# A change to a kernel

A Trainium2 kernel in raw Bass. Each change is traced through the code before it is run; then its result is given, and at the end why.

## The inputs

From the reference program:

~~~python
kernel_name = 'mk_seq_preln_d2_jaxref_r8_9f075a'
~~~

The reference program's inputs, by name, type and shape:

~~~text
L0_attn_x: float32 [1, 1024, 512]
L0_attn_Wqkv: float32 [512, 384]
L0_attn_bqkv: float32 [384]
L0_attn_Wo: float32 [128, 512]
L0_attn_bo: float32 [512]
L0_ffn_w1: float32 [1792, 512]
L0_ffn_mean_w1: float32 [1792, 512]
L0_ffn_w2: float32 [512, 1792]
L0_ffn_mean_w2: float32 [512, 1792]
L0_ffn_w3: float32 [1792, 512]
L0_ffn_mean_w3: float32 [1792, 512]
L1_attn_q_a_w: float32 [512, 192]
L1_attn_q_a_norm_w: float32 [192]
L1_attn_q_b_w: float32 [192, 6144]
L1_attn_kv_a_w: float32 [512, 128]
L1_attn_kv_a_norm_w: float32 [64]
L1_attn_kv_b_w: float32 [64, 8192]
L1_attn_o_w: float32 [4096, 512]
L1_attn_idx_wq_w: float32 [512, 2048]
L1_attn_idx_wk_w: float32 [512, 128]
L1_attn_idx_weights_w: float32 [512, 16]
L1_ffn_lora_A: float32 [8, 16, 512]
L1_ffn_lora_B: float32 [8, 512, 16]
L1_ffn_W: float32 [512, 512]
L1_ffn_bias: float32 [512]
L1_ffn_lora_weights: float32 [8]
~~~

## The kernel

This version passes the check below. Parts that the changes do not touch are left out, as marked.

~~~python
from contextlib import ExitStack
import numpy as np
import concourse.bass as bass
from concourse import mybir
F32 = mybir.dt.float32
F32R = mybir.dt.float32r
BF16 = mybir.dt.bfloat16
I8 = mybir.dt.int8
ALU = mybir.AluOpType
ACT = mybir.ActivationFunctionType
AXX = mybir.AxisListType.X
P = 128
S = 1024
HID = 512
NT = S // P
NK = HID // P
D0 = 128
INTER = 1792
NI = INTER // P
HEADS, NOPE, ROPE, VD = 32, 128, 64, 128
QKD = NOPE + ROPE
QR, KR = 192, 64
IDXH, IDXD, TOPK = 16, 128, 128
PAIRS = HEADS // 2
LATW = QR + KR + ROPE + IDXH
LORA_N, LORA_R, LORA_SCALE = 8, 16, 2.0
EPS = 1e-5
BIG = 1.0e30
FUTURE = -3.0e38
# ... lines 30 to 39 stand in the diff
W2_FROM = NI // 2
TRI = [P * (t * (t + 1) // 2) for t in range(NT + 1)]
INDEX_TILES = ((1, 2, 3), (4, 5), (6, 7))
INDEX_COLS = ((P, 512), (512, 768), (768, 1024))
STEPS = 3 * IDXH
PAIR_AT = {24: 0, 28: 1, 32: 2, 34: 3, 37: 4, 39: 5, 42: 6, 44: 7}
LATER = len(PAIR_AT)
TAIL_ORDER = [(_step[0], int(_step[1:])) for _step in
              "P8 F0 F1 P9 F2 F3 P10 P11 M0 P12 L0 M1 P13 L1 M2 P14 L2 M3 P15 L3".split()]
TAIL_ACT = {8: "F0 F1", 9: "F2 F3", 11: "E0 E1", 12: "R0 E2", 13: "R1 E3", 14: "R2", 15: "R3"}
# ... lines 50 to 57 stand in the diff
    T20 T21 S2+ C0+ S3+ T22 T23 Q2+ C1+ T0+ Q3+ S4+ V3 T1+ S5+ S6+ C2+ S7+ T2+ T3+ C3+ Y0 T4+ Y1 T5+ Y2 S8+ T6+
    T7+ S9+ Y3"""
ACT_ORDER = """T10 T11 V0 T12 R0+ S11 S12 S13 T13 V1 T14 T15 S14 T16 T17 S15 T18 V2 T19 R1+ T20 T21 S0+ S1+ T22 W0 T23 S2+
    S3+ T0+ V3 T1+ R2+ W1 S4+ S5+ T2+ S6+ T3+ S7+ T4+ R3+ T5+ T6+ S8+ T7+ S9+ T8+ S10+ T9+"""
POOL_ORDER = """S8 S9 G0+ S10 S11 S12 R0+ G1+ S13 S14 S15 R1+ S0+ S1+ W0 S2+ G2+ S3+ W1 G3+ S4+ S5+ R2+ S6+ R3+ S7+"""
def steps(order, period):
    for step in order.split():
# ... lines 65 to 73 left out
NORM_ORDER = "T0 T1 T2 L0 T3 L1 L2 T4 T5 L3 T6 L4 T7 L5 L6 L7"
NORM_EVICT = "T0 T1 T2 L0 T3 L1 R T4 L2 T5 L3 T6 L4 T7 L5 L6 L7"
GROUPS = []
for _i in range(16):
    GROUPS.append([])
    for _c in range(1 if _i % NT < 4 else 2):
        GROUPS[_i].append((_c, sum(map(len, GROUPS))))
NG = sum(map(len, GROUPS))
GROUP = [(_i, _c, min(4, _i % NT + 1 - 4 * _c)) for _i in range(16) for _c, _g in GROUPS[_i]]
def build(nc, x_in, wqkv, bqkv, wo, bo, w1, m1, w2, m2, w3, m3, qa, qan, qb, kva, kvan, kvb, ow,
          iwq, iwk, iww, lA, lB, lW, lbias, lcoef, cos_q, sin_q, cos_k, sin_k, out,
          wq_d, wuvo_d, wfin_d):
    ctx = ExitStack()
    with ctx:
        def sem(name):
            return ctx.enter_context(nc.semaphore(name))
        def sbin(scope, name, shape, dt=F32):
            return scope.enter_context(nc.sbuf_tensor(name, shape, dt))
        def sb(name, shape, dt=F32):
            return sbin(ctx, name, shape, dt)
        x = sb("x", [P, NT * HID])
        xn_h = sb("xn_h", [P, NK, S], F32R)
        xn_l = sb("xn_l", [P, NK, S], F32R)
        ident = sb("ident", [P, P])
        ones = sb("ones", [P, P])
        stats = sb("stats", [P, NT * 6])
        mv = sb("mv", [P, NT, 2])
        rs_var = sb("rs_var", [P, 16])
        rs_sqrt = sb("rs_sqrt", [P, 16])
# ... lines 103 to 106 left out
        row_bc = sb("row_bc", [P, HID])
        n_scope = ExitStack()
        xn_t = sbin(n_scope, "xn_t", [P, 2, HID])
        n_scope.close()
        oT = sb("oT", [P, 2, HID], F32R)
        ps = ctx.enter_context(nc.psum_tensor("ps", [P, 8, 512], F32))
# ... lines 113 to 119 stand in the diff
        a_scope = ExitStack()
        qkT_h = sbin(a_scope, "qkT_h", [P, 2, S], F32R)
        qkT_l = sbin(a_scope, "qkT_l", [P, 2, S], F32R)
        v_h = sbin(a_scope, "v_h", [P, NT, D0], F32R)
        v_l = sbin(a_scope, "v_l", [P, NT, D0], F32R)
        bq_col = sbin(a_scope, "bq_col", [P, 2])
        bv_bc = sbin(a_scope, "bv_bc", [P, D0])
        wo_h = sbin(a_scope, "wo_h", [P, HID], F32R)
# ... lines 128 to 137 stand in the diff
        weff = sbin(f_scope, "weff", [P, 3, 512])
        wc = sbin(f_scope, "wc", [P, 2, 2, 2, 512], F32R)
        wc_h, wc_l = wc[:, :, 0], wc[:, :, 1]
        w2_h = sbin(f_scope, "w2_h", [P, 2, 512], F32R)
# ... lines 142 to 144 left out
        f_scope.close()
        xn1 = p0[:, 0:2, :].rearrange("p a s -> p (a s)").rearrange("p (t n) -> p t n", t=4)
        weff2 = (weff[:, 2, :], p0[:, 2, 0:512])
        w_scope.close()
        l_scope = ExitStack()
# ... lines 150 to 155 left out
        i_scope = ExitStack()
# ... lines 157 to 192 left out
        lW_sb = sbin(r_scope, "lW_sb", [P, NK, HID])
        wf0 = sbin(r_scope, "wf0", [P, HID])
        pr_even = sbin(r_scope, "pr_even", [P, 2, 512 + HID], F32R)
        pr_buf = (pr_even[:], pr_hl[:])
        wf = (wf0[:], lB_sb[:].rearrange("p k n -> p (k n)"))
        r_scope.close()
        i_scope.close()
        h_scope = ExitStack()
# ... lines 201 to 205 left out
        wuvo_h = sbin(h_scope, "wuvo_h", [P, 2, HID], F32R)
        wuvo_l = sbin(h_scope, "wuvo_l", [P, 2, HID], F32R)
# ... lines 208 to 216 left out
        wfin_h, wfin_l = (t[:].rearrange("p a s -> p (a s)").rearrange("p (k n) -> p k n", k=NK)
                          for t in (qc_h[0], qc_l[0]))
        h_scope.close()
# ... lines 220 to 232 stand in the diff
        ff_we, ff_tr, ff_hi, ff_lo = sems("ff_", "we tr hi lo")
        ff_we2, ff_tr2, ff_w2 = sems("ff_", "we2 tr2 w2")
        ff_gate, ff_up, ff_silu, ff_mul = sems("ff_", "gate up silu mul")
        fd_whi, fd_w, fd_hhi, fd_h, fd_mm, ff_y, ff_x = sems("fd_", "whi w hhi h mm y x")
        lt_ld, lt_w, lt_mm, lt_ev, lt_norm, lt_tr, lt_hi, lt_lo = sems("lt_", "ld w mm ev norm tr hi lo")
        lt_rot, lt_v = sems("lt_", "rot v")
        ik_ld, ik_w, ik_mm, ik_hi, ik_lo = sems("ik_", "ld w mm hi lo")
        ix_wh, ix_w, ix_q, ix_qhi, ix_qlo, ix_s, ix_r, ix_acc, ix_mask = sems("ix_", "wh w q qhi qlo s r acc mask")
        tk_max, tk_rep, tk_mask, tk_last = sems("tk_", "max rep mask last")
        pr_t, pr_tev, pr_mm, pr_out_w, pr_ev, pr_z, pr_sp = sems("pr_", "t tev mm out ev z sp")
        pr_ldq, pr_ldo = sems("pr_ldq", "0 1"), sems("pr_ldo", "0 1")
        pr_st = sems("pr_st", "0 1")
        pr_pe = sem("pr_pe")
        hd_ldq, hd_ldu = sems("hd_ldq", "0 1"), sems("hd_ldu", "0 1")
        hd_go, hd_wz, hd_q, hd_ev, hd_mc, hd_rc, hd_rot, hd_qhi, hd_qlo = sems("hd_", "go wz q ev mc rc rot qhi qlo")
        hd_s, hd_max, hd_exp, hd_rec, hd_p, hd_tr, hd_hi, hd_lo = sems("hd_", "s max exp rec p tr hi lo")
        hd_o, hd_ocp, hd_of, hd_ohi, hd_olo, hd_y, hd_x = sems("hd_", "o ocp of ohi olo y x")
        en_ld, en_tb, en_bt, en_mm, en_f, en_hi, en_lo, en_st = sems("en_", "ld tb bt mm f hi lo st")
        en_bias, en_y, en_o, en_c = sems("en_", "bias y o c")
        block = ctx.enter_context(nc.Block())
        def reach(e, signal, count):
            if count > 0:
                e.wait_ge(signal, count)
# ... lines 256 to 258 left out
        def f(ap):
            return ap.bitcast(F32)
        def mm3(pe, dst, lh, ll, rh, rl, start, stop):
            pe.matmul(dst, lh, rl, start=start, stop=False)
            pe.matmul(dst, ll, rh, start=False, stop=False)
            return pe.matmul(dst, lh, rh, start=False, stop=stop)
        def tile(t):
            return slice(t * P, (t + 1) * P)
        def xt(t):
            return x[:, t * HID:(t + 1) * HID]
        def two_banks(b, w=1024):
            return ps[:, b:b + 2, :].rearrange("p a n -> p (a n)")[:, 0:w]
        def index_tiles(step):
            phase, head = divmod(step, IDXH)
            tiles = INDEX_TILES[phase]
            first = IDXH * sum(map(len, INDEX_TILES[:phase])) + head * len(tiles)
# ... lines 275 to 288 left out
        def wt_chunk(chunk):
            m = min(chunk // NI, 2)
            return m, chunk - NI * m, 512 if m < 2 else 448
        def ring(chunk):
            slot, width = RING[chunk][0], wt_chunk(chunk)[2]
            return wring[:, slot, 0:width] if slot < 3 else row_bc[:, 0:width]
        def w2_chunk(g):
            return base[2][:].rearrange("p (c n) -> p c n", c=NK)[:, :, tile(g)]
        def norm_buf(l, t):
            return xn1[:, t % 4, :] if l == 1 else xn_t[:, t % 2, :]
        def norm_bank(l, t):
            return ps[:, t % 2 if l != 1 else t if t < 4 else 6 + t % 2, :]
        def h_chunk(g, half):
            return base[half][:, g * 512:(g + 1) * 512]
        def row(v, n, parts=P):
            return v.rearrange("(a n) -> a n", a=1).broadcast_to([parts, n])
# ... lines 305 to 318 stand in the diff
                rows, mrows = (a.rearrange("(c p) n -> p c n", p=P) for a in pairs[m])
                dst = base[m][:, s * width:(s + 1) * width]
                slot = ring(chunk)
                if m < 2:
                    ws, ms = rows[:, s, :], mrows[:, s, :]
                else:
# ... lines 325 to 336 stand in the diff
            for a, w, src in ((0, QR, qa), (QR, KR + ROPE, kva), (QR + KR + ROPE, IDXH, iww)):
                sp.dma_start(wlat_raw[:, :, a:a + w], src.rearrange("(k p) n -> p k n", p=P)).then_inc(lt_ld, 16)
            sp.wait_ge(ff_y, NT)
# ... lines 340 to 350 left out
            sp.dma_start(norm_bc[:, 0:QR], row(qan, QR)).then_inc(ld_l, 16)
            sp.dma_start(norm_bc[:, QR:QR + KR], row(kvan, KR)).then_inc(ld_l, 16)
            sp.dma_start(cosk[:], cos_k).then_inc(ld_l, 16)
            sp.dma_start(sink[:], sin_k).then_inc(ld_l, 16)
            sp.dma_start(cosq[:], cos_q).then_inc(ld_l, 16)
            sp.dma_start(sinq[:], sin_q).then_inc(ld_l, 16)
# ... lines 357 to 366 left out
            def load_final(part):
# ... lines 368 to 370 left out
                elif part < NK + LORA_N:
                    n = part - NK
                    sp.dma_start(lc_col[n * LORA_R:(n + 1) * LORA_R, :], row(lcoef[n:n + 1], 1, LORA_R)).then_inc(en_ld, 16)
# ... lines 374 to 386 left out
            def load_wq(pair):
                cols, slot = ds(pair * 256, 256), pair % 2
                for m, dst in enumerate((wq_h, wq_l)):
                    sp.dma_start(f(dst[:, slot, 0, :]), wq_d[m, 0:P, cols]).then_inc(hd_ldq[slot], 16)
                    sp.dma_start(f(dst[0:KR, slot, 1, :]), wq_d[m, P:QR, cols]).then_inc(hd_ldq[slot], 16)
                sp.dma_start(f(wq_h[KR:P, slot, 1, :]), wq_d[0, P:QR, cols]).then_inc(hd_ldq[slot], 16)
            def load_wuvo(pair):
                for m, dst in enumerate((wuvo_h, wuvo_l)):
                    sp.dma_start(f(dst[:, pair % 2, :]), wuvo_d[m, ds(pair * P, P), :]).then_inc(hd_ldu[pair % 2], 16)
# ... lines 396 to 437 left out
            for m, dst in enumerate((wfin_h, wfin_l)):
                sp.dma_start(f(dst).rearrange("p k n -> p (k n)"), wfin_d[m]).then_inc(ld_e, 16)
            sp.dma_start(row_bc[:], row(lbias, HID)).then_inc(ld_e, 16)
            meet(sp, 1)
            for t in range(NT):
                sp.wait_ge(en_o, t + 1)
                sp.dma_start(out[0, tile(t), :], xt(t)).then_inc(st_out, 16)
            sp.wait_ge(st_out, 16 * NT)
        @block.gpsimd
        def _(pool):
# ... lines 448 to 454 left out
            for chunk in range(WCHUNKS):
                m, s, width = wt_chunk(chunk)
                slot = ring(chunk)
                pool.wait_ge(ld_w[RING[chunk][0]], 32 * (RING[chunk][2] + 1))
                pool.tensor_tensor(slot, slot, base[m][:, s * width:(s + 1) * width], ALU.subtract).then_inc(wt_d, 1)
# ... lines 460 to 462 left out
            pool.tensor_tensor(wlat_l[:], wlat_raw[:], f(wlat_h[:]), ALU.subtract).then_inc(lt_w, 1)
# ... lines 464 to 466 left out
            pool.tensor_tensor(iwq_l[:, 1], iwq_raw[:, 2], f(iwq_h[:, 1]), ALU.subtract).then_inc(ik_w, 1)
# ... lines 468 to 471 left out
            def index_weights_lo(step):
                pool.wait_ge(ix_wh, step + 1)
                pool.tensor_tensor(iwq_l[:, step % 2], iwq_raw[:, step % 3], f(iwq_h[:, step % 2]),
                                   ALU.subtract).then_inc(ix_w, 1)
# ... lines 476 to 481 left out
            def index_lo(step):
                lo, hi = INDEX_COLS[step // IDXH]
                pool.wait_ge(ix_qhi, step + 1)
                pool.tensor_tensor(iqT_l[:, step % 2, 0:hi - lo], iq_f[:, step % 2, 0:hi - lo],
                                   f(iqT_h[:, step % 2, 0:hi - lo]), ALU.subtract).then_inc(ix_qlo, 1)
# ... lines 487 to 495 left out
            def lat_values():
# ... lines 497 to 502 left out
                pool.tensor_tensor(vt[:, :, 1], lv, f(vt[:, :, 0]), ALU.subtract).then_inc(lt_v, 1)
# ... lines 504 to 515 left out
            for step in range(STEPS):
# ... lines 517 to 522 left out
                if step == 1:
                    pool.wait_ge(lt_ev, NT)
                    pool.wait_ge(ld_l, 16 * 6)
# ... lines 526 to 546 left out
            def rotate_lo(p, i):
# ... lines 548 to 550 left out
                pool.tensor_tensor(qc_l[p % 2][:, h, c], rop[:, i % 2, 0, :], f(qc_h[p % 2][:, h, c]),
                                   ALU.subtract).then_inc(hd_qlo, 1)
            for kind, i in TAIL_ORDER:
                if kind == "P":
                    split_pair(i)
                elif kind == "F":
                    pool.wait_ge(en_hi, i + 1)
                    pool.tensor_tensor(wfin_l[:, i, :], wf[i % 2], f(wfin_h[:, i, :]), ALU.subtract).then_inc(en_lo, 1)
                elif kind == "M":
# ... lines 560 to 565 left out
                    pool.tensor_tensor(rop[:, i % 2, 0, :], rop[:, i % 2, 0, :], rop[:, i % 2, 1, :], ALU.subtract)\
# ... lines 567 to 569 left out
            def head_period(period):
                for kind, i, p in steps(POOL_ORDER, period):
                    if kind == "S":
                        w = (i % NT + 1) * P
                        pool.wait_ge(hd_rec, 8 * p + i // 2 + 1)
                        pool.tensor_scalar(pm[:, i % 4, 0:w], pm[:, i % 4, 0:w], smx[:, 32 + i:33 + i], 0.0,
                                           ALU.mult, ALU.add).then_inc(hd_p, 1)
# ... lines 577 to 580 left out
                    else:
                        c = slice(512 * i, 512 * i + 512)
                        pool.wait_ge(hd_ohi, 2 * p + i + 1)
                        pool.tensor_tensor(ol_l[:, p % 2, c], ol_f[:, i, :], f(ol_h[:, p % 2, c]), ALU.subtract)\
# ... lines 585 to 588 left out
            pool.wait_ge(ld_e, 48)
            for t in range(NT):
                pool.wait_ge(ln_xn, NT * 3 + t + 1)
                pool.tensor_tensor(xt(t), xt(t), row_bc[:], ALU.add).then_inc(en_bias, 1)
        @block.scalar
        def _(act):
# ... lines 595 to 601 stand in the diff
                act.activation(xn_h[:, :, tile(t)], norm_bank(l, t).rearrange("p (k s) -> p k s", k=NK),
                               COPY).then_inc(ln_hi, 1)
            chunks = list(range(WCHUNKS))
            def weight_chunk():
                chunk = chunks.pop(0)
                m, s, width = wt_chunk(chunk)
                slot = ring(chunk)
                act.wait_ge(wt_d, chunk + 1)
                act.activation(sgn[m][:, s * width:(s + 1) * width], slot, ACT.Sign)
# ... lines 611 to 629 stand in the diff
                act.activation(wc_h[:, g % 2, k, :], ps[:, 4 + k, :], COPY).then_inc(ff_hi, 1)
            def weight_down(g):
# ... lines 632 to 652 stand in the diff
                        sqrt(1, 4)
                        weight_hi(0, 0)
# ... lines 655 to 662 stand in the diff
            act.activation(table[:, 1:2], ones[:, 0:1], ACT.Silu)
            for t in range(4, NT):
                norm_hi(1, t)
            def gate_silu(g, half):
                act.wait_ge(ff_gate, 2 * g + half + 1)
                reach(act, ff_mul, 2 * (g - 1) + half + 1)
                act.activation(xn_t[:, half, :], ps[:, half, :], ACT.Silu).then_inc(ff_silu, 1)
            def down_hi(g):
                reach(act, fd_mm, g - 1)
                act.wait_ge(ff_w2, g + 1)
                act.activation(w2_h[:, g % 2, :].rearrange("p (c n) -> p c n", c=NK), w2_chunk(g), COPY)\
                    .then_inc(fd_whi, 1)
                for half in range(2):
                    act.wait_ge(ff_mul, 2 * g + half + 1)
                    act.activation(hT_h[:, g % 2, 512 * half:512 * half + 512], h_chunk(g, half), COPY)\
                        .then_inc(fd_hhi, 1)
            for g in range(NI):
                if g + 1 < NI:
# ... lines 681 to 683 left out
                if g + 1 < NI:
                    weight_hi(g + 1, 1)
                for _ in range(DOWN_CHUNKS.get(g, 0)):
                    weight_chunk()
# ... lines 688 to 695 left out
            def index_weights_hi(step):
# ... lines 697 to 700 left out
                act.activation(iwq_h[:, step % 2], iwq_raw[:, step % 3], COPY).then_inc(ix_wh, 1)
            for step in NORM_EVICT.split():
                t = int(step[1:] or 0)
                if step[0] == "T":
                    act.wait_ge(ln_tr, NT * 2 + t + 1)
                    act.activation(xn_h[:, :, tile(t)], ps[:, t % 2, :].rearrange("p (k s) -> p k s", k=NK),
                                   COPY).then_inc(ln_hi, 1)
                elif step[0] == "L":
                    act.wait_ge(lt_mm, t + 1)
                    act.activation(lat[:, t, :], ps[:, 2 + t % 4, 0:LATW], COPY).then_inc(lt_ev, 1)
# ... lines 711 to 713 left out
            for b in range(2):
                act.wait_ge(ik_mm, b + 1)
                act.activation(ikT_h[:, b * 512:(b + 1) * 512], ps[:, b, :], COPY).then_inc(ik_hi, 1)
            def lat_hi(t):
                act.wait_ge(lt_tr, t + 1)
                act.activation(latT_h[:, :, tile(t)], ps[:, 6 + t % 2, 0:3 * P].rearrange("p (k s) -> p k s", k=3),
                               COPY).then_inc(lt_hi, 1)
            def index_hi(step):
# ... lines 722 to 724 left out
                act.activation(iqT_h[:, step % 2, 0:hi - lo], ps[:, step % 2, 0:hi - lo], COPY).then_inc(ix_qhi, 1)
# ... lines 726 to 729 left out
            def pair_transposed(j):
# ... lines 731 to 733 left out
                act.activation(kvbT[:].rearrange("p a n -> p (a n)"), ps[:, bank, 0:4 * KR], COPY).then_inc(pr_tev, 1)
                act.wait_ge(pr_t, 2 * j + 2)
                act.activation(qbT[:].rearrange("p a n -> p (a n)"), ps[:, bank + 1, 0:2 * QR], COPY).then_inc(pr_tev, 1)
# ... lines 737 to 742 left out
            def pair_evict(j):
# ... lines 744 to 749 left out
                act.activation(pr_out[:, j % 2, 512:1024], ps[:, pair_bank(j) + 1, :], COPY).then_inc(pr_out_w, 1)
            def pair_hi(j):
                act.wait_ge(pr_out_w, j + 1)
                reach(act, pr_st[j % 2], 48 * (j // 2))
                act.activation(pr_buf[j % 2][:, 0, :], pr_out[:, j % 2, :], COPY).then_inc(pr_ev, 1)
# ... lines 755 to 775 left out
            def rotate_hi(p, i):
                h, n = divmod(i, 2)
                act.wait_ge(hd_rot, 4 * p + i + 1)
                act.activation(qc_h[p % 2][:, h, 512 * n:512 * n + 512], rop[:, i % 2, 0, :],
                               COPY).then_inc(hd_qhi, 1)
            def rotate_evict(i):
# ... lines 782 to 785 left out
                act.activation(rop[KR:P, i % 2, 1, :], ps[0:KR, i, :], COPY).then_inc(hd_ev, 1)
            def final_evict(k):
                act.wait_ge(en_mm, k + 1)
                reach(act, en_lo, k - 1)
                act.activation(wf[k % 2], ps[:, FINAL_BANKS[k], :], COPY).then_inc(en_f, 1)
                act.activation(wfin_h[:, k, :], ps[:, FINAL_BANKS[k], :], COPY).then_inc(en_hi, 1)
            act.wait_ge(en_ld, 16 * (2 + NK + LORA_N))
            act.activation(lc2_col[:], lc_col[:], COPY, scale=LORA_SCALE).then_inc(en_c, 1)
# ... lines 794 to 816 left out
            def head_period(period):
                for kind, i, p in steps(ACT_ORDER, period):
# ... lines 819 to 823 left out
                    elif kind == "T":
                        tq, c, nk = GROUP[i]
                        dst = pTa_h[:] if tq % NT < 4 else pTx_h
                        act.wait_ge(hd_tr, NG * p + i + 1)
                        act.activation(dst[:, 4 * c:4 * c + nk, tile(tq % 4)],
                                       ps[:, 4 + i % 2, 0:nk * P].rearrange("p (k s) -> p k s", k=nk),
                                       COPY).then_inc(hd_hi, 1)
                    elif kind == "V":
                        h, b = divmod(i, 2)
                        mine, other = slice(KR * h, KR * h + KR), slice(KR * (1 - h), KR * (1 - h) + KR)
                        act.wait_ge(hd_o, 4 * p + i + 1)
                        reach(act, hd_olo, 2 * (p - 1) + b + 1)
                        act.activation(ol_f[mine, b, :], ps[other, 6, :], COPY).then_inc(hd_ocp, 1)
                    elif kind == "W":
                        act.wait_ge(hd_of, 4 * p + i + 3)
                        reach(act, hd_y, 4 * p)
                        act.activation(ol_h[:, p % 2, 512 * i:512 * i + 512], ol_f[:, i, :], COPY).then_inc(hd_ohi, 1)
# ... lines 841 to 845 left out
            sqrt(6, NT)
            for t in range(NT):
                norm_hi(3, t)
        @block.vector
        def _(dve):
            def rsqrt(k, n, first=0):
# ... lines 852 to 860 stand in the diff
                dve.drain()
                dve.tensor_tensor(q, q, v, ALU.mult)
                dve.drain()
                dve.tensor_scalar(q, q, -0.5, 1.5, ALU.mult, ALU.add)
                dve.drain()
                dve.tensor_tensor(r, r, q, ALU.mult)
                dve.drain()
            def split(hi, lo, src):
                dve.tensor_copy(hi, src)
# ... lines 870 to 879 stand in the diff
                dve.tensor_scalar(rs_var[:, 0:NT], mv[:, :, 1], EPS, None, ALU.add)
                rsqrt(k, NT)
            def norm_lo(l, t):
                dve.wait_ge(ln_hi, NT * l + t + 1)
                dve.tensor_tensor(xn_l[:, :, tile(t)], norm_bank(l, t).rearrange("p (k s) -> p k s", k=NK),
                                  f(xn_h[:, :, tile(t)]), ALU.subtract).then_inc(ln_lo, 1)
            def norm_scale(l, t):
                if t >= (4 if l == 1 else 2):
                    dve.wait_ge(ln_tr, NT * l + t - (3 if l == 1 else 1))
                dve.tensor_scalar(norm_buf(l, t), xt(t), mv[:, t, 0:1], rs_out[:, t:t + 1],
                                  ALU.subtract, ALU.mult).then_inc(ln_xn, 1)
            def half_norm(k, first):
                dve.drain()
                for t in range(first, first + 4):
                    dve.bn_aggr(mv[:, t, :], stats[:, 6 * t:6 * t + 6])
# ... lines 895 to 931 stand in the diff
                dve.tensor_scalar(coef[:, m:m + 1], coef[:, m:m + 1], 1.0 / (INTER * HID), None, ALU.mult)
                dve.drain()
            def effective(s, k):
                dve.scalar_tensor_tensor(weff[:, k, :], sgn[k][:, ds(s * 512, 512)], coef[:, k:k + 1],
                                         base[k][:, ds(s * 512, 512)], ALU.mult, ALU.add).then_inc(ff_we, 1)
            def effective_down(s):
                reach(dve, ff_tr2, s - 1)
                sg, bs, dst = (a.rearrange("p (c n) -> p c n", c=NK) for a in (sgn[2][:], base[2][:], weff2[s % 2]))
                dve.scalar_tensor_tensor(dst, sg[:, :, ds(s * P, P)], coef[:, 2:3], bs[:, :, ds(s * P, P)],
                                         ALU.mult, ALU.add).then_inc(ff_we2, 1)
            def weight_lo(g, k):
                dve.wait_ge(ff_hi, 2 * g + k + 1)
                dve.tensor_tensor(wc_l[:, g % 2, k, :], ps[:, 4 + k, :], f(wc_h[:, g % 2, k, :]),
                                  ALU.subtract).then_inc(ff_lo, 1)
# ... lines 946 to 952 stand in the diff
                    effective(0, 0)
                    means(1, NI, 2 * NI)
                    effective(0, 1)
                    half_norm(1, 0)
                    for t in range(4):
                        norm_scale(1, t)
                    weight_lo(0, 0)
                    weight_lo(0, 1)
                if kind == "S":
# ... lines 962 to 964 left out
                    dve.tensor_scalar(sm0[:, NT + i:NT + i + 1], sm0[:, i:i + 1], -float(D0) ** -0.5, None, ALU.mult)\
                        .then_inc(at_max, 1)
                elif kind == "T":
                    for c in range(2):
                        dve.wait_ge(at_hi, 2 * i + c + 1)
                        dst = (slice(None), slice(4 * c, 4 * c + 4), tile(i % 4))
                        dve.tensor_tensor(pTx_l[dst], ps[:, 4 + c, :].rearrange("p (k s) -> p k s", k=4),
                                          f(pTx_h[dst]), ALU.subtract).then_inc(at_lo, 1)
                elif kind == "O":
                    dve.wait_ge(at_ohi, i + 1)
                    dve.tensor_tensor(oT[:, 1, :], ps[:, 6, :], f(oT[:, 0, :]), ALU.subtract).then_inc(at_ot, 1)
                    dve.reciprocal(sm0[:, 3 * NT + 4 * i:3 * NT + 4 * i + 4], sm0[:, 2 * NT + 4 * i:2 * NT + 4 * i + 4])
                    dve.drain()
                    if i == 1:
                        for t in range(4):
                            norm_lo(1, t)
                else:
                    dve.wait_ge(at_y, i + 1)
                    dve.scalar_tensor_tensor(xt(i), ps[:, 7 - i % 2, :], sm0[:, 3 * NT + i:3 * NT + i + 1], xt(i),
                                             ALU.mult, ALU.add).then_inc(at_x, 1)
# ... lines 985 to 996 left out
            def gate_mul(g, half):
                dve.wait_ge(ff_silu, 2 * g + half + 1)
                dve.wait_ge(ff_up, 2 * g + half + 1)
                dve.tensor_tensor(h_chunk(g, half), ps[:, 2 + half, :], xn_t[:, half, :], ALU.mult).then_inc(ff_mul, 1)
            def down_lo(g):
# ... lines 1002 to 1005 left out
                for half in range(2):
                    c = slice(512 * half, 512 * half + 512)
                    dve.wait_ge(fd_hhi, 2 * g + half + 1)
# ... lines 1009 to 1027 left out
            def down_add(i):
                dve.wait_ge(ff_y, i + 1)
                dve.tensor_tensor(xt(i), xt(i), ps[:, i, :], ALU.add).then_inc(ff_x, 1)
# ... lines 1031 to 1059 left out
            for b in range(2):
                c = slice(512 * b, 512 * b + 512)
                dve.wait_ge(ik_hi, b + 1)
                dve.tensor_tensor(ikT_l[:, c], ps[:, b, :], f(ikT_h[:, c]), ALU.subtract).then_inc(ik_lo, 1)
# ... lines 1064 to 1084 left out
            def lat_work(step):
# ... lines 1086 to 1089 left out
                elif step == 2:
                    lat_squares(QR, KR)
                    lat_means(1, KR)
                    dve.drain().then_inc(rs_v, 1)
                elif step == 4:
                    newton(5, 16)
                    dve.wait_ge(ld_l, 16 * 6)
# ... lines 1097 to 1102 left out
                elif LAT_AT <= step < LAT_AT + NT:
# ... lines 1104 to 1109 left out
                    dve.tensor_tensor(latT_h[KR:P, 1, tile(t)], src[KR:P, P:2 * P],
                                      f(latT_h[KR:P, 1, tile(t)]), ALU.subtract).then_inc(lt_lo, 1)
# ... lines 1112 to 1151 left out
            def output_add(i, bank, last):
                dve.tensor_tensor(xt(i), xt(i), ps[:, bank, :], ALU.add).then_inc(hd_x, 1)
# ... lines 1154 to 1156 left out
            def head_period(period):
                for kind, i, p in steps(DVE_ORDER, period):
# ... lines 1159 to 1172 left out
                    elif kind == "T":
# ... lines 1174 to 1177 left out
                        dve.tensor_tensor(dl[at], ps[:, 4 + i % 2, 0:nk * P].rearrange("p (k s) -> p k s", k=nk),
                                          f(dh[at]), ALU.subtract).then_inc(hd_lo, 1)
                    elif kind == "V":
# ... lines 1181 to 1183 left out
                        dve.tensor_tensor(ol_f[r, b, :], ps[r, 6, :], ol_f[r, b, :], ALU.add).then_inc(hd_of, 1)
# ... lines 1185 to 1196 left out
            norm_stats(3, 6)
            for t in range(NT + 2):
                if t < NT:
                    norm_scale(3, t)
                if 1 <= t <= NT:
                    norm_lo(3, t - 1)
                if t >= 2:
                    dve.wait_ge(en_bias, t - 1)
                    dve.wait_ge(en_y, t - 1)
                    dve.tensor_tensor(xt(t - 2), xt(t - 2), ps[:, 2 + (t + 1) % 2, :], ALU.add).then_inc(en_o, 1)
        @block.tensor
        def _(pe):
# ... lines 1209 to 1219 left out
            pe.wait_ge(at_w, 1)
            for u in range(4):
                m, n = divmod(u, 2)
                c = slice(512 * n, 512 * n + 512)
                for k in range(NK):
# ... lines 1225 to 1237 stand in the diff
                    pe.wait_ge(ff_lo, 2 * (g - 1) + k + 1)
                for c in range(NK):
                    last = pe.transpose(ps[:, 4 + k, tile(c)], weff[:, k, tile(c)], ident[:])
                last.then_inc(ff_tr, 1)
            def transposes_down(g):
                pe.wait_ge(ff_we2, g + 1)
                reach(pe, ff_w2, g - 1)
# ... lines 1245 to 1257 stand in the diff
                        last = mm3(pe, ps[:, 2 * (i % 2) + n, :], qkT_h[:, 0, tile(i)], qkT_l[:, 0, tile(i)],
                                   qkT_h[:, 1, c], qkT_l[:, 1, c], True, True)
                    last.then_inc(at_s, 1)
# ... lines 1261 to 1275 stand in the diff
                    for k in range(NT):
                        if i == 1 and k == 5:
                            transposes(0, 0)
                            transposes(0, 1)
                        last = mm3(pe, ps[:, 6, :], v_h[:, k, :], v_l[:, k, :], pTx_h[:, k, :], pTx_l[:, k, :],
                                   k == 0, k == NT - 1)
                    last.then_inc(at_o, 1)
                    if i == 1:
                        for t in range(4):
# ... lines 1285 to 1290 stand in the diff
                        True, True).then_inc(at_y, 1)
            def project(g, k, half, done):
                tokens = slice(512 * half, 512 * half + 512)
                pe.wait_ge(ff_lo, 2 * g + k + 1)
                if g == 0:
                    pe.wait_ge(ln_lo, NT + 4 * half + 4)
                if k == 0:
                    reach(pe, ff_silu, 2 * (g - 1) + half + 1)
                else:
                    reach(pe, ff_mul, 2 * (g - 1) + half + 1)
                for c in range(NK):
                    last = mm3(pe, ps[:, 2 * k + half, :], wc_h[:, g % 2, k, tile(c)], wc_l[:, g % 2, k, tile(c)],
                               xn_h[:, c, tokens], xn_l[:, c, tokens], c == 0, c == NK - 1)
# ... lines 1304 to 1312 left out
            for g in range(1, NI):
                for k, done in ((0, ff_gate), (1, ff_up)):
                    if g + 1 < NI:
# ... lines 1316 to 1330 left out
            for g in range(NI - 2):
                for i in DOWN_FIRST if g == 0 else range(NT):
                    if g == 0:
                        if i == 7:
                            pe.wait_ge(ff_w2, NI)
                        elif i < 4:
                            pe.wait_ge(ff_mul, 2 * (NI - 1) + i % 2 + 1)
                    last = down(g, i)
                last.then_inc(fd_mm, 1)
            for i in range(NT):
                down(NI - 2, i)
                down(NI - 1, i).then_inc(ff_y, 1)
# ... lines 1343 to 1383 left out
            def index_scores(step):
                par, first = step % 2, INDEX_COLS[step // IDXH][0]
# ... lines 1386 to 1485 left out
            def head_period(period):
                for kind, i, p in steps(PE_ORDER, period):
# ... lines 1488 to 1534 left out
                    elif kind == "Y":
                        half = 1 - p % 2
                        pe.wait_ge(hd_olo, 2 * p + half + 1)
# ... lines 1538 to 1556 left out
            for t in range(NT + 1):
                if t < NT:
                    norm_tile(3, t)
                if t:
                    if t == 1:
                        pe.wait_ge(ld_e, 48)
# ... lines 1563 to 1574 left out
def rope_tables():
# ... lines 1576 to 1579 left out
    ones, zero = np.ones((ROPE // 2, S), np.float32), np.zeros((ROPE // 2, S), np.float32)
# ... lines 1581 to 1584 left out
def kernel(**inputs):
# ... lines 1586 to 1589 left out
    for name, a in [(n, inputs[n]) for n in _INS] + list(rope_tables().items()):
        a = np.ascontiguousarray(a)
        arrays[f"in_{name}"] = a
        args.append(nc.dram_tensor(f"in_{name}", a.shape, F32, kind="ExternalInput").ap())
    args.append(nc.dram_tensor("out", (1, S, HID), F32, kind="ExternalOutput").ap())
    for name, shape in (("wq", (2, QR, PAIRS * 256)), ("wuvo", (2, PAIRS * P, HID)),
                        ("wfin", (2, P, NK * HID))):
        args.append(nc.dram_tensor(name, shape, F32).ap())
    build(nc, *args)
    return _run(nc, [arrays], core_ids=[0]).results[0]["out"]
~~~

## The check

Each version is built for the chip and then run in the instruction-level simulator with its race detector on. The run must end, and the outputs must be finite and agree with the reference within bounds. A version can fail by a data race, a semaphore race, a deadlock, NaN or inf, wrong values, a read of memory that it has not written, or a refusal by the build. The simulator fills memory that was never written with NaN and refuses most reads of bytes that still belong to an earlier tile.

## Change 1, to the kernel above

~~~diff
--- before.py
+++ after.py
@@ -30,10 +30,9 @@
 TAKEN = -3.3e38
 LIFT, SHRINK = 3.2e38, 1.0e-8
 WCHUNKS = 2 * NI + 16
-ROW_FREE = 9
 RING = []
 for _c in range(WCHUNKS):
-    _slot = _c % 3 if _c < ROW_FREE else (_c - ROW_FREE) % 4
+    _slot = _c % 4
     _users = [_n for _n in range(_c) if RING[_n][0] == _slot]
     RING.append((_slot, _users[-1] if _users else None, len(_users)))
 DOWN_CHUNKS = {0: 2, 1: 3, 2: 3, 3: 3, 4: 3, 5: 2}
@@ -50,8 +49,12 @@
 LAT_AT = 9
 def ds(start, size):
     return bass.ds(start, size)
-ATT_ORDER = [(_step[0], int(_step[1:])) for _step in
-             "S0 S1 S2 T0 S3 T1 S4 T2 S5 T3 S6 O0 T4 Y0 Y1 S7 Y2 T5 Y3 T6 T7 O1 Y4 Y5 Y6 Y7".split()]
+def items(order):
+    return [(step[0], int(step[1:])) for step in order.split()]
+ATT_PE = items("S0 S1 V0 V1 V2 V3 S2 V4 V5 V6 V7 T0 S3 T1 S4 T2 S5 T3 S6 O0 T4 S7 Y0 Y1 T5 Y2 T6 Y3 T7 O1 "
+               "Y4 Y5 Y6 Y7")
+ATT_ACT = items("S0 S1 C2 V0 C2 S2 C1 V1 T0 C1 T1 S3 T2 S4 C1 T3 S5 C1 S6 C3 O0 T4 C1 S7 T5 C1 T6 C1 T7 O1")
+ATT_DVE = items("S0 S1 W0 V0 S2 B0 V1 T0 S3 T1 S4 T2 S5 T3 S6 B4 O0 T4 S7 Y0 Y1 T5 Y2 T6 Y3 T7 O1 Y4 Y5 Y6 Y7")
 PE_ORDER = """T9 Q0+ S11 T10 V0 S12 T11 Q1+ T12 S13 T13 V1 T14 S14 T15 S15 T16 T17 V2 S0+ T18 T19 S1+ Q2+ T20 T21 S2+ S3+
     T22 T23 Q3+ S4+ T0+ V3 T1+ T2+ S5+ S6+ T3+ S7+ Y0 Y1 T4+ T5+ Y2 S8+ S9+ T6+ T7+ Y3 S10+ T8+"""
 DVE_ORDER = """C4 S10 T8 Q0+ T9 T10 S11 T11 V0 S12 T12 C5 S13 Q1+ C6 T13 V1 T14 S14 T15 S15 T16 T17 C7 S0+ T18 T19 S1+ V2
@@ -113,7 +116,14 @@
         pTx_h = xn_h[:].rearrange("p k s -> p (k s)").rearrange("p (b q) -> p b q", q=512)
         pTx_l = xn_l[:].rearrange("p k s -> p (k s)").rearrange("p (b q) -> p b q", q=512)
         w_scope = ExitStack()
-        base = [sbin(w_scope, f"base{m}", [P, NI * 512]) for m in range(3)]
+        base = [sbin(w_scope, f"base{m}", [P, NI * 512]) for m in range(2)]
+        q_scope = ExitStack()
+        attn_raw = sbin(q_scope, "attn_raw", [P, NK * 3 * D0 + HID])
+        bo_bc = sbin(q_scope, "bo_bc", [P, HID])
+        wqkv_h = sbin(q_scope, "wqkv_h", [P, NK, 3 * D0], F32R)
+        wqkv_l = sbin(q_scope, "wqkv_l", [P, NK, 3 * D0], F32R)
+        q_scope.close()
+        base.append(sbin(w_scope, "base2", [P, NI * 512]))
         sgn = [sbin(w_scope, f"sgn{m}", [P, NI * 512], I8) for m in range(3)]
         absum = sbin(w_scope, "absum", [P, WCHUNKS])
         coef = sbin(w_scope, "coef", [P, 3])
@@ -128,10 +138,6 @@
         wo_l = sbin(a_scope, "wo_l", [P, HID], F32R)
         sm0 = sbin(a_scope, "sm0", [P, 4 * NT])
         wring = sbin(a_scope, "wring", [P, 3, 512])
-        q_scope = ExitStack()
-        wqkv_h = sbin(q_scope, "wqkv_h", [P, NK, 3 * D0], F32R)
-        wqkv_l = sbin(q_scope, "wqkv_l", [P, NK, 3 * D0], F32R)
-        q_scope.close()
         p0 = sbin(a_scope, "p0", [P, 3, S])
         a_scope.close()
         f_scope = ExitStack()
@@ -220,13 +226,14 @@
         l_scope.close()
         def sems(prefix, names):
             return [sem(prefix + n) for n in names.split()]
-        ld_x, ld_a, ld_l, ld_e = sems("ld_", "x a l e")
+        ld_a, ld_l, ld_e = sems("ld_", "a l e")
+        ld_x = sems("ld_x", "0 1")
         ix_slot = sems("ix_", "ld0 ld1 ld2")
-        ld_w, row_free = sems("ld_w", "0 1 2 3"), sem("row_free")
+        ld_w = sems("ld_w", "0 1 2 3")
         consts, phase, st_out = sem("consts"), sem("phase"), sem("st_out")
         ln_xn, ln_tr, ln_hi, ln_lo = sems("ln_", "xn tr hi lo")
         rs_v, rs_s = sems("rs_", "v s")
-        at_w, at_proj, at_q, at_qkv, at_v = sems("at_", "w proj q qkv v")
+        at_rv, at_rs, at_w, at_proj, at_q, at_qkv, at_vhi, at_v, at_b = sems("at_", "rv rs w proj q qkv vhi v b")
         at_s, at_max, at_exp, at_tr, at_hi, at_lo = sems("at_", "s max exp tr hi lo")
         at_o, at_ohi, at_ot, at_y, at_x = sems("at_", "o ohi ot y x")
         wt_d, wt_abs, wt_tot = sems("wt_", "d abs tot")
@@ -305,14 +312,14 @@
         @block.sync
         def _(sp):
             for t in range(NT):
-                sp.dma_start(xt(t), x_in[0, tile(t), :]).then_inc(ld_x, 16)
-            sp.dma_start(base[2][:, 0:NK * 3 * D0].rearrange("p (k n) -> p k n", k=NK),
+                sp.dma_start(xt(t), x_in[0, tile(t), :]).then_inc(ld_x[t // 4], 16)
+            sp.dma_start(attn_raw[:, 0:NK * 3 * D0].rearrange("p (k n) -> p k n", k=NK),
                          wqkv.rearrange("(k p) n -> p k n", p=P)).then_inc(ld_a, 16)
-            sp.dma_start(base[2][:, 2048:2048 + HID], wo).then_inc(ld_a, 16)
             with nc.allow_non_contiguous_dma(reason="a small bias column"):
                 sp.dma_start(bq_col[:], bqkv[0:2 * D0].rearrange("(a p) -> p a", p=P)).then_inc(ld_a, 16)
             sp.dma_start(bv_bc[:], row(bqkv[2 * D0:3 * D0], D0)).then_inc(ld_a, 16)
-            sp.dma_start(row_bc[:], row(bo, HID)).then_inc(ld_a, 16)
+            sp.dma_start(attn_raw[:, NK * 3 * D0:], wo).then_inc(ld_a, 16)
+            sp.dma_start(bo_bc[:], row(bo, HID)).then_inc(ld_a, 16)
             pairs = ((w1, m1), (w3, m3), (w2, m2))
             for chunk in range(WCHUNKS):
                 m, s, width = wt_chunk(chunk)
@@ -325,12 +332,12 @@
                     c = slice((s % 4) * 448, (s % 4) * 448 + 448)
                     ws, ms = rows[:, s // 4, c], mrows[:, s // 4, c]
                 if chunk == 2 * NI:
-                    sp.wait_ge(at_w, 1)
+                    sp.wait_ge(at_w, 2)
+                    sp.wait_ge(at_proj, 6)
+                    sp.wait_ge(at_b, 2)
                 number, last, _ = RING[chunk]
                 if last is not None:
                     sp.wait_ge(wt_abs, last + 1)
-                elif number == 3:
-                    sp.wait_ge(row_free, 1)
                 sp.dma_start(dst, ms).then_inc(ld_w[number], 16)
                 sp.dma_start(slot, ws).then_inc(ld_w[number], 16)
             sp.wait_ge(ff_up, 2 * NI)
@@ -595,7 +602,7 @@
             COPY = ACT.Copy
             def sqrt(k, n, first=0):
                 c = slice(first, first + n)
-                act.wait_ge(rs_v, k + 1)
+                act.wait_ge(rs_v, k)
                 act.activation(rs_sqrt[:, c], rs_var[:, c], ACT.Sqrt).then_inc(rs_s, 1)
             def norm_hi(l, t):
                 act.wait_ge(ln_tr, NT * l + t + 1)
@@ -611,19 +618,25 @@
                 act.drain()
                 act.activation(slot, slot, ACT.Abs, accum_out=absum[:, chunk:chunk + 1])
                 act.drain().then_inc(wt_abs, 1)
-            sqrt(0, NT)
-            for t in range(NT):
-                norm_hi(0, t)
-                if t >= 1:
-                    weight_chunk()
+            for half in range(2):
+                act.wait_ge(at_rv, half + 1)
+                c = slice(4 * half, 4 * half + 4)
+                act.activation(rs_sqrt[:, c], rs_var[:, c], ACT.Sqrt).then_inc(at_rs, 1)
+                for t in range(4 * half, 4 * half + 4):
+                    norm_hi(0, t)
+                    if t >= 3:
+                        weight_chunk()
+            for _ in range(4):
+                weight_chunk()
             for u in range(4):
                 act.wait_ge(at_proj, u + 1)
                 if u >= 2:
                     act.wait_ge(at_qkv, u - 1)
                 act.activation(xn_t[:, u % 2, :], ps[:, u, :], ACT.Identity,
                                bias=bq_col[:, u // 2:u // 2 + 1]).then_inc(at_q, 1)
-                weight_chunk()
-            for _ in range(6):
+                if u < 2:
+                    weight_chunk()
+            for _ in range(3):
                 weight_chunk()
             def weight_hi(g, k):
                 act.wait_ge(ff_tr, 2 * g + k + 1)
@@ -632,21 +645,25 @@
                 act.wait_ge(ff_tr2, g + 1)
                 act.activation(w2_chunk(g), ps[:, 6 + g % 2, :].rearrange("p (c n) -> p c n", c=NK), COPY)\
                     .then_inc(ff_w2, 1)
-            for kind, i in ATT_ORDER:
+            for kind, i in ATT_ACT:
                 if kind == "S":
                     act.wait_ge(at_max, i + 1)
                     act.activation(p0[:, i % 3, :], two_banks(2 * (i % 2)), ACT.Exp,
                                    bias=sm0[:, NT + i:NT + i + 1], scale=float(D0) ** -0.5,
                                    accum_out=sm0[:, 2 * NT + i:2 * NT + i + 1])
                     act.drain().then_inc(at_exp, 1)
-                    weight_chunk()
+                elif kind == "C":
+                    for _ in range(i):
+                        weight_chunk()
+                elif kind == "V":
+                    act.wait_ge(at_proj, 5 + i)
+                    act.activation(v_h[:, 4 * i:4 * i + 4, :], ps[:, 6 + i, :].rearrange("p (k s) -> p k s", k=4), COPY)\
+                        .then_inc(at_vhi, 1)
                 elif kind == "T":
                     for c in range(2):
                         act.wait_ge(at_tr, 2 * i + c + 1)
                         act.activation(pTx_h[:, 4 * c:4 * c + 4, tile(i % 4)],
                                        ps[:, 4 + c, :].rearrange("p (k s) -> p k s", k=4), COPY).then_inc(at_hi, 1)
-                    if i in (4, 5):
-                        weight_chunk()
                 elif kind == "O":
                     if i == 1:
                         act.activation(table[:, 0:1], ones[:, 0:1], ACT.Sqrt)
@@ -655,8 +672,6 @@
                         weight_hi(0, 1)
                     act.wait_ge(at_o, i + 1)
                     act.activation(oT[:, 0, :], ps[:, 6, :], COPY).then_inc(at_ohi, 1)
-                    if i == 0:
-                        weight_chunk()
             for t in range(4):
                 norm_hi(1, t)
             sqrt(2, 4, 4)
@@ -852,9 +867,11 @@
                 dve.drain().then_inc(rs_v, 1)
                 newton(k, n, first)
             def newton(k, n, first=0):
+                dve.wait_ge(rs_s, k)
+                root(n, first)
+            def root(n, first):
                 c = slice(first, first + n)
                 v, r, q = rs_var[:, c], rs_out[:, c], rs_tmp[:, c]
-                dve.wait_ge(rs_s, k + 1)
                 dve.reciprocal(r, rs_sqrt[:, c])
                 dve.drain()
                 dve.tensor_tensor(q, r, r, ALU.mult)
@@ -870,10 +887,6 @@
                 dve.drain()
                 return dve.tensor_tensor(lo, src, f(hi), ALU.subtract)
             def norm_stats(l, k):
-                for t in range(NT if l == 0 else 0):
-                    dve.wait_ge(ld_x, 16 * NT)
-                    dve.bn_stats(stats[:, 6 * t:6 * t + 6], xt(t))
-                dve.drain()
                 for t in range(NT):
                     dve.bn_aggr(mv[:, t, :], stats[:, 6 * t:6 * t + 6])
                 dve.drain()
@@ -895,37 +908,44 @@
                 dve.drain()
                 dve.tensor_scalar(rs_var[:, first:first + 4], mv[:, first:first + 4, 1], EPS, None, ALU.add)
                 rsqrt(k, 4, first)
-            def norm(l, k):
-                norm_stats(l, k)
-                for t in range(NT):
-                    norm_scale(l, t)
-                    if t >= 1:
-                        norm_lo(l, t - 1)
-                norm_lo(l, NT - 1)
+            raw = attn_raw[:, 0:NK * 3 * D0].rearrange("p (k n) -> p k n", k=NK)
+            def first_norm(half):
+                c = slice(4 * half, 4 * half + 4)
+                dve.wait_ge(ld_x[half], 64)
+                for t in range(4 * half, 4 * half + 4):
+                    dve.bn_stats(stats[:, 6 * t:6 * t + 6], xt(t))
                 dve.drain()
-            norm(0, 0)
-            dve.wait_ge(ld_a, 80)
-            raw = base[2][:, 0:NK * 3 * D0].rearrange("p (k n) -> p k n", k=NK)
-            split(wqkv_h[:], wqkv_l[:], raw)
-            split(wo_h[:], wo_l[:], base[2][:, 2048:2048 + HID])
+                for t in range(4 * half, 4 * half + 4):
+                    dve.bn_aggr(mv[:, t, :], stats[:, 6 * t:6 * t + 6])
+                dve.drain()
+                dve.tensor_scalar(rs_var[:, c], mv[:, c, 1], EPS, None, ALU.add)
+                dve.drain().then_inc(at_rv, 1)
+                dve.wait_ge(at_rs, half + 1)
+                root(4, 4 * half)
+            first_norm(0)
+            for t in range(4):
+                norm_scale(0, t)
+                if t >= 1:
+                    norm_lo(0, t - 1)
+            first_norm(1)
+            for t in range(4, NT):
+                norm_scale(0, t)
+                norm_lo(0, t - 1)
+                if t == 4:
+                    dve.wait_ge(ld_a, 80)
+                split(wqkv_h[:, t - 4, :], wqkv_l[:, t - 4, :], raw[:, t - 4, :])
+            norm_lo(0, NT - 1)
             dve.drain().then_inc(at_w, 1)
-            for t in range(NT):
-                dve.tensor_tensor(xt(t), xt(t), row_bc[:], ALU.add)
-            dve.drain().then_inc(row_free, 1)
             for u in range(4):
                 m, n = divmod(u, 2)
                 c = slice(512 * n, 512 * n + 512)
                 dve.wait_ge(at_q, u + 1)
                 split(qkT_h[:, m, c], qkT_l[:, m, c], xn_t[:, u % 2, :])
                 dve.drain().then_inc(at_qkv, 1)
-            for b in range(2):
-                dve.wait_ge(at_proj, 5 + b)
-                tmp = xn_t[:, b, :].rearrange("p (k s) -> p k s", k=4)
-                for i in range(4):
-                    dve.tensor_tensor(tmp[:, i, :], ps[:, 4 + b, tile(i)], bv_bc[:], ALU.add)
-                dve.drain()
-                split(v_h[:, 4 * b:4 * b + 4, :], v_l[:, 4 * b:4 * b + 4, :], tmp)
-                dve.drain().then_inc(at_v, 1)
+            def values(b):
+                dve.wait_ge(at_vhi, b + 1)
+                dve.tensor_tensor(v_l[:, 4 * b:4 * b + 4, :], ps[:, 6 + b, :].rearrange("p (k s) -> p k s", k=4),
+                                  f(v_h[:, 4 * b:4 * b + 4, :]), ALU.subtract).then_inc(at_v, 1)
             def means(m, a, b):
                 dve.tensor_reduce(coef[:, m:m + 1], ps[:, 7, a:b], AXX, ALU.add)
                 dve.drain()
@@ -946,7 +966,19 @@
             def row_stats(i):
                 dve.wait_ge(at_x, i + 1)
                 dve.bn_stats(stats[:, 6 * i:6 * i + 6], xt(i))
-            for kind, i in ATT_ORDER:
+            for kind, i in ATT_DVE:
+                if kind == "V":
+                    values(i)
+                    continue
+                if kind == "W":
+                    split(wo_h[:], wo_l[:], attn_raw[:, NK * 3 * D0:])
+                    dve.drain().then_inc(at_w, 1)
+                    continue
+                if kind == "B":
+                    for t in range(i, i + 4):
+                        dve.tensor_tensor(xt(t), xt(t), bo_bc[:], ALU.add)
+                    dve.drain().then_inc(at_b, 1)
+                    continue
                 if kind == "O" and i == 1:
                     dve.wait_ge(wt_tot, 1)
                     means(0, 0, NI)
@@ -1225,13 +1257,14 @@
                     last = mm3(pe, ps[:, u, :], wqkv_h[:, k, tile(m)], wqkv_l[:, k, tile(m)],
                                xn_h[:, k, c], xn_l[:, k, c], k == 0, k == NK - 1)
                 last.then_inc(at_proj, 1)
-            for t in range(NT):
+            def value_tile(t):
+                dst = ps[:, 6 + t // 4, tile(t % 4)]
+                pe.matmul(dst, ones[0:1, :], bv_bc[0:1, :], start=True, stop=False)
                 for k in range(NK):
-                    last = mm3(pe, ps[:, 4 + t // 4, tile(t % 4)], xn_h[:, k, tile(t)], xn_l[:, k, tile(t)],
-                               wqkv_h[:, k, tile(2)], wqkv_l[:, k, tile(2)], k == 0, k == NK - 1)
+                    last = mm3(pe, dst, xn_h[:, k, tile(t)], xn_l[:, k, tile(t)],
+                               wqkv_h[:, k, tile(2)], wqkv_l[:, k, tile(2)], False, k == NK - 1)
                 if t % 4 == 3:
                     last.then_inc(at_proj, 1)
-            pe.wait_ge(at_qkv, 4)
             def transposes(g, k):
                 pe.wait_ge(ff_we, 2 * g + k + 1)
                 if g:
@@ -1245,13 +1278,18 @@
                 for c in range(NK):
                     last = pe.transpose(ps[:, 6 + g % 2, tile(c)], weff2[g % 2][:, tile(c)], ident[:])
                 last.then_inc(ff_tr2, 1)
-            for kind, i in ATT_ORDER:
+            for kind, i in ATT_PE:
+                if kind == "V":
+                    value_tile(i)
+                    continue
                 if kind == "T" and i == 7:
                     pe.wait_ge(wt_abs, 2 * NI)
                     pe.wait_ge(at_x, 3)
                     pe.matmul(ps[:, 7, 0:2 * NI], ones[:], absum[:, 0:2 * NI], start=True, stop=True).then_inc(wt_tot, 1)
                 if kind == "S":
-                    if i >= 2:
+                    if i == 0:
+                        pe.wait_ge(at_qkv, 4)
+                    elif i >= 2:
                         pe.wait_ge(at_exp, i - 1)
                     for n in range(2):
                         c = slice(512 * n, 512 * n + 512)
@@ -1261,15 +1299,13 @@
                 elif kind == "T":
                     pe.wait_ge(at_exp, i + 1)
                     for c in range(2):
-                        if i == 0:
-                            pe.wait_ge(at_v, c + 1)
-                        else:
-                            pe.wait_ge(at_lo, 2 * i + c - 1)
+                        reach(pe, at_lo, 2 * i + c - 1 if i else 0)
                         for k in range(4):
                             last = pe.transpose(ps[:, 4 + c, tile(k)], p0[:, i % 3, tile(4 * c + k)], ident[:])
                         last.then_inc(at_tr, 1)
                 elif kind == "O":
                     pe.wait_ge(at_lo, 8 * (i + 1))
+                    pe.wait_ge(at_v, 2)
                     if i:
                         pe.wait_ge(at_ot, i)
                         pe.wait_ge(at_x, 4)
@@ -1285,6 +1321,8 @@
                             norm_tile(1, t)
                 else:
                     pe.wait_ge(at_ot, i // 4 + 1)
+                    if i == 0:
+                        pe.wait_ge(at_w, 2)
                     if i >= 2:
                         pe.wait_ge(at_x, i - 1)
                     mm3(pe, ps[:, 7 - i % 2, :], oT[:, 0, tile(i % 4)], oT[:, 1, tile(i % 4)], wo_h[:], wo_l[:],
~~~

### Trace

1. Hunks in diff order.
   - Ring: all chunks go to slot `_c % 4`, and slot 3 is `row_bc`. `ROW_FREE` goes.
   - Orders: three per-engine attention orders replace `ATT_ORDER`.
   - Buffers: `attn_raw`, `bo_bc` and `wqkv_h/l` now lie under `base2`, `wqkv_h/l` no longer under `p0`.
   - Semaphores: `ld_x` is split in two; `at_rv`, `at_rs`, `at_vhi`, `at_b` are new; `row_free` goes.
   - SP: new targets, and new waits at chunk 28.
   - ACT: `sqrt` waits on `rs_v >= k`; chunk placement changes; `V` evicts banks 6 and 7.
   - DVE: `newton` waits on `rs_s >= k`, `root` is split out, `norm_stats` loses its first loop and a `dve.drain()`, and `first_norm`, `values`, `W`, `B` are added.
   - PE: the value bias becomes a K=1 matmul, values go to banks 6/7, waits move.

2. Does the overlay fit? `attn_raw` is 2048 floats = 8192 B, `bo_bc` 2048 B, and `wqkv_h` and `wqkv_l` 6144 B each, together 22528 B. `base2` is 14*512*4 = 28672 B, so all four lie inside it. The old `q_scope` sat under `p0` (12288 B), so its removal leaves `wring` and `p0` where they were.

3. Who overwrites that area? SP first writes `base[2]` at chunk 28. It waits for `at_w` 2 (both splits have read `attn_raw`), `at_proj` 6 (PE is past its last read of `wqkv`) and `at_b` 2 (both `bo_bc` additions drained). These three cover every reader.

4. Loads. `ld_x[0]` and `ld_x[1]` get four DMAs each, and the wait is 64, so it is full. `ld_a` gets wqkv, bq, bv, wo, bo: 5*16 = 80, full. The DVE wait at `t == 4` comes before its first `raw` read. PE's `bv_bc` read and ACT's `bq_col` read follow through `at_w` and `at_proj`.

5. Ring. Chunk 0 to slot 0, chunk 3 to `row_bc`, chunk 4 waits for `wt_abs` 1, chunk 27 for 24. `bo` is no longer in `row_bc`, so chunk 3 needs no release. Each slot has one chunk in flight, so `32*(n+1)` is unambiguous.

6. Chunk count on ACT. The norm loop gives t=3..7, 5; then 4 make 9; u<2 makes 11; 3 make 14. `ATT_ACT` has C2 C2 C1 C1 C1 C1 C3 C1 C1 C1 = 14, total 28. `DOWN_CHUNKS` adds 16, making 44. All 28 precede ACT `T7`, so PE's `wt_abs` 28 before T7 can be reached, and none needs the blocked chunk 28.

7. First norm. DVE `first_norm(1)` waits for `at_rs` 2, which ACT gives after `norm_hi(0,3)` and chunk 0. That needs `ln_tr` 4, whose inputs `norm_scale(0,3)` has already written; the bank 1 predecessor was read by `norm_lo(0,1)`. No cycle. `norm_scale(0,4)` reuses buffer 0 and waits for `ln_tr` 3, which closes it.

8. Projections. Banks 0..3 start after `at_w` 1, set by a drain after `norm_lo(0,7)`. S0 waits for `at_qkv` 4, so banks 0..3 are free. Value tiles use banks 6 and 7, unused until then. `ones[0:1,:]` and `bv_bc[0:1,:]` are both F32 SBUF operands at partition 0, and the [128,128] output fits the bank. `start=True` clears the bits of the whole bank, but each 128-column group finishes before the next begins, so earlier data stays, as the Trainium skill's PSUM page describes. The bias lies along d, the right axis. Where PE waits for `ones` is in lines left out.

9. Values against other users. ACT V0 waits for `at_proj` 5, DVE V0 for `at_vhi` 1, and PE O0 for `at_v` 2 before bank 6. `pTx_h` aliases `xn_h`, but T0 follows V7 on PE, and ACT writes only after `at_tr`.

10. Cross-engine orders. ACT has T1 before S3, while PE has S3 before T1: PE S3 needs `at_exp` 2, already given; T1 needs `at_lo` 1 and 2 from DVE T0. ACT T2 before S4: PE S4 needs `at_exp` 3, given. ACT T3 before S5: PE S5 needs `at_exp` 4 from S3, given. ACT S7 follows T4; PE S7 needs only `at_exp` 6. `p0[i % 3]` reuse: S3 after T0, S6 after T3, S7 after T4, each ordered by ACT's own `at_tr` wait. The orders advance.

11. Banks 6/7 late. Y0 waits for `at_ot` 1 and `at_w` 2, Y2 for `at_x` 1, the sum matmul into bank 7 for `at_x` 3, O1 for `at_x` 4. DVE reads the sums before O1's `at_ot`, which Y4 awaits. Closed.

12. Sqrt numbering. The first norm no longer counts on `rs_v`/`rs_s`, so k=1 waits for 1 and k=6 for 6. The count shifts together; `newton(5,16)` goes through the same wait. `half_norm` is untouched.

13. `norm_stats`. The old body ran the l=0 loop, then an unconditional `dve.drain()`, then `bn_aggr`. The new body starts directly with
   `dve.bn_aggr(mv[:, t, :], stats[:, 6 * t:6 * t + 6])`.
   It still serves `norm_stats(3, 6)`, whose `stats` are written earlier on DVE by `bn_stats`. What now lies between the last `bn_stats` and the read? `row_stats` shows the style: a wait for the x addition, then `bn_stats` with no increment and no drain. `half_norm` begins with its own drain for exactly this, and `first_norm` has one between `bn_stats` and `bn_aggr`. The later statistics callers are in lines left out, and the diff does not touch them, so no drain was moved into them.

14. Is queue order enough? The Trainium skill's VectorE page says that a same-engine read after write is not made safe by the pipeline flush between operations; a semaphore or the like is required. The `bn_aggr` of tile 7 comes seven instructions after the last write, which would probably give right numbers, but no printed line orders the pair. The removed drain was the printed ordering for the whole-tensor norms.

15. Weighing. Overlay, ring, banks, counts and orders all close. What remains is the dropped drain in `norm_stats`: an unordered `bn_stats` write and `bn_aggr` read of `stats` on DVE, which a race detector would be expected to report. An unseen drain at the callers could save it. The forecast is a data race, with moderate confidence.

Verdict before the run: it fails with a data race (chance of passing: 42 in 100).

### Result

The version passed the check. It also gave the right result on a Trainium2 chip.

## Why change 1 passed

A near version deadlocked:

~~~text
DeadlockException: Deadlock detected!
simulate(): machine quiescent with 32 timeline(s) still parked — deadlock:
  core 0 I-149: parked on SemWait { wait: SyncWait { sync_type: semaphore, id: 142, ant_name: Some("wt_abs"), wait_mode: sem_ge_imm, wait_value: Some(25), wait_reg: None }, receive_overhead_ns: 0 }
  core 0 I-2138: parked on SemWait { wait: SyncWait { sync_type: semaphore, id: 133, ant_name: Some("at_tr"), wait_mode: sem_ge_imm, wait_value: Some(15), wait_reg: None }, receive_overhead_ns: 8 }
[cut]
~~~

From that version to this one:

~~~diff
--- before.py
+++ after.py
@@ -54,5 +54,5 @@
 ATT_PE = items("S0 S1 V0 V1 V2 V3 S2 V4 V5 V6 V7 T0 S3 T1 S4 T2 S5 T3 S6 O0 T4 S7 Y0 Y1 T5 Y2 T6 Y3 T7 O1 "
                "Y4 Y5 Y6 Y7")
-ATT_ACT = items("S0 S1 C2 V0 C1 S2 C1 V1 T0 C1 T1 S3 T2 S4 C1 T3 S5 C1 S6 C1 O0 T4 C1 S7 T5 C1 T6 C1 T7 O1")
+ATT_ACT = items("S0 S1 C2 V0 C2 S2 C1 V1 T0 C1 T1 S3 T2 S4 C1 T3 S5 C1 S6 C3 O0 T4 C1 S7 T5 C1 T6 C1 T7 O1")
 ATT_DVE = items("S0 S1 W0 V0 S2 B0 V1 T0 S3 T1 S4 T2 S5 T3 S6 B4 O0 T4 S7 Y0 Y1 T5 Y2 T6 Y3 T7 O1 Y4 Y5 Y6 Y7")
 PE_ORDER = """T9 Q0+ S11 T10 V0 S12 T11 Q1+ T12 S13 T13 V1 T14 S14 T15 S15 T16 T17 V2 S0+ T18 T19 S1+ Q2+ T20 T21 S2+ S3+
@@ -625,5 +625,5 @@
                 for t in range(4 * half, 4 * half + 4):
                     norm_hi(0, t)
-                    if t >= 4:
+                    if t >= 3:
                         weight_chunk()
             for _ in range(4):
~~~

The easiest break is the hand-placed supply of weight chunks on ACT. Before `T7`, PE executes `pe.wait_ge(wt_abs, 2 * NI)`, which is 28, and ACT's own `T7` needs the `at_tr` that follows.

With `if t >= 3`, ACT does 5 + 4 + 2 + 3 = 14 chunks before `ATT_ACT`. The C items before `T7` add 2+2+1+1+1+1+3+1+1+1 = 14, so the total is exactly 28. None of those needs chunk 28, whose load SP holds back.

The near version did 13, then 11, so 24. SP, likely I-149, waits for `wt_abs` 25: chunk 28 reuses slot 0 after chunk 24, and `sp.wait_ge(wt_abs, last + 1)` asks for 25. ACT, likely I-2138, waits for `at_tr` 15, which is 2*7+0+1, the first half of `T7`. PE's wait for 28 is in the cut part, likely parked too. The differing lines supply the four missing chunks, one by `t >= 3` and three by `C2` and `C3`.

The deciding rule comes from the code: the increments ACT issues before `T7` must reach the count PE demands before `T7`. The message fits it: a wait for `wt_abs` 25 is parked, so the count had not reached 28.

The trace in hindsight. Steps 14 and 15 went wrong. Step 13 rightly reported the removed `dve.drain()` in `norm_stats`, but step 15 turned the lack of a printed drain into the forecast, with no printed pair shown to be unordered. Step 14 cited the VectorE page as requiring "a semaphore or the like". The same passage also says one intervening DVE op removed the stale read. In `norm_stats` the `bn_aggr` instructions for tiles 0 to 6 stand between any tile 7 `bn_stats` and its reader, as step 14 itself counted; for tile 0, if the statistics are taken in tile order, the later `bn_stats` do. That pointed to right values on a chip; whether the detector would accept the pair without a drain was assumed, not shown. The passing version does lack that drain in `norm_stats`, and neither the check nor the chip run showed a fault. Step 6 counted correctly and closed the real risk.

To carry over. When work is redistributed over per-engine order lists, count the increments an engine issues before the item where another engine demands a total, as with the 28 chunks before `T7`. For a forecast of a data race, a removed drain is a finding only once a concrete pair of conflicting accesses that no wait or drain orders is shown.
